# A change to a kernel

A Trainium2 kernel in raw Bass. Each change is traced through the code before it is run; then its result is given, and at the end why.

## The inputs

From the reference program:

~~~python
kernel_name = 'mk_rec_standalone_d1_rec_r8_4a066f'
_drawn_inputs = setup_inputs
def setup_inputs(seed: int=0):
    np.random.seed(seed)
    _w = jnp.asarray
    def _rec_inputs():
        import jax
        import jax.numpy as jnp
        _rk = jax.random.key(seed)
        r_x = -0.000292821 + 1.00034 * jax.random.normal(jax.random.fold_in(_rk, 1), (2048, 1024), jnp.float32)
        r_user_indices = jax.random.randint(jax.random.fold_in(_rk, 2), (2048,), 1, 9999, jnp.int32)
        r_item_indices = jax.random.randint(jax.random.fold_in(_rk, 3), (2048,), 2, 9994, jnp.int32)
        return (r_x, r_user_indices, r_item_indices)
    r_x, r_user_indices, r_item_indices = _rec_inputs()
    def _L0_rec_setup():
        import jax, jax.numpy as jnp
        import numpy as np
        IN_F = 1024
        OUT_F = 1024
        R = 16
        NUM_USERS = 1250
        NUM_ITEMS = 1250
        BATCH = 512
        SCALING = 32.0 / 16.0
        key = jax.random.key(seed)
        ks = jax.random.split(key, 9)
        return {'x': jax.random.normal(ks[0], (BATCH, IN_F), dtype=jnp.float32), 'user_indices': jax.random.randint(ks[1], (BATCH,), 0, NUM_USERS, dtype=jnp.int32), 'item_indices': jax.random.randint(ks[2], (BATCH,), 0, NUM_ITEMS, dtype=jnp.int32), 'W_base': jax.random.normal(ks[3], (OUT_F, IN_F), dtype=jnp.float32) * 0.02, 'b_base': jax.random.normal(ks[4], (OUT_F,), dtype=jnp.float32) * 0.02, 'A': jax.random.normal(ks[5], (R, IN_F), dtype=jnp.float32) * 0.02, 'B_user': jax.random.normal(ks[6], (NUM_USERS, OUT_F, R), dtype=jnp.float32) * 0.02, 'B_item': jax.random.normal(ks[7], (NUM_ITEMS, OUT_F, R), dtype=jnp.float32) * 0.02, 'W_common': jax.random.normal(ks[8], (OUT_F, R), dtype=jnp.float32) * 0.02}
    _L0_rec_all = _L0_rec_setup()
    _L0_rec_in = {k: v for k, v in _L0_rec_all.items() if k in ('W_base', 'b_base', 'A', 'B_user', 'B_item', 'W_common')}
    del _L0_rec_all
    return {'r_x': r_x, 'r_user_indices': r_user_indices, 'r_item_indices': r_item_indices, 'L0_rec_W_base': _L0_rec_in['W_base'], 'L0_rec_b_base': _L0_rec_in['b_base'], 'L0_rec_A': _L0_rec_in['A'], 'L0_rec_B_user': _L0_rec_in['B_user'], 'L0_rec_B_item': _L0_rec_in['B_item'], 'L0_rec_W_common': _L0_rec_in['W_common']}
def setup_inputs(seed=0):
    import zlib
    import numpy as np
    out = dict(_drawn_inputs(seed))
    spreads = {}
    factors = {}
    for name, (base, spread) in spreads.items():
        noise = np.random.default_rng([zlib.crc32(name.encode()), seed]).standard_normal(out[name].shape)
        drawn = base * np.exp(spread * noise) if base else spread * noise
        out[name] = jnp.asarray(drawn.astype(out[name].dtype))
    for name, factor in factors.items():
        out[name] = (out[name] * factor).astype(out[name].dtype)
    return out
~~~

## The kernel

This version passes the check below. Parts that the changes do not touch are left out, as marked.

~~~python
from contextlib import ExitStack
import concourse.bass as bass
from concourse import mybir
P = 128
BATCH, IN_F, OUT_F, R = 2048, 1024, 1024, 16
ROWS = 1250
TABLES = 2
KC = IN_F // P
BANK = 512
HALVES = OUT_F // BANK
TILES = BATCH // P
COLS = TILES * TABLES
UT = 2
UNITS = TILES // UT
US = UT * P
RING = 4
LOW_RING = 3
AFTER = 4
PIECES0 = 4
PIECES = 2
WIDE = 6
SETS = 6
ADDED = 4
SETC = 6
ACC_OF = (0, 1, 2, 0, 1, 2)
ACCS = 3
RB = 2
CHUNKS = R // RB
CHUNK = RB * OUT_F
SLOTS = 3
TABLE_CHUNKS = TABLES * ROWS * CHUNKS
ABSENT = float(1 << 19)
INFO = 2 + 2 * R
MAINS = 3
BLOCKS = 8
LEFT = 32
BIAS_LO, BIAS_HI = R, R + 1
NLT = UT * P + P
TURNS_A = ("at0", "at1", "lt0", "at2", "lt1", "lt2", "at3", "lt3", "at4", "lt4", "at5", "lt5", "at6", "lt6", "at7", "lt7")
TURNS_B = ("rank", "rows0", "rows1", "a0", "a1", "a2", "ent0", "ent1", "a3", "a4", "a5", "ent2", "ent3", "a6", "ent4",
           "a7", "ent5")
def cols_of(s):
    if s < ADDED:
        return [((s // TABLES) * WIDE + j, s % TABLES) for j in range(WIDE)]
    t0 = (ADDED // TABLES) * WIDE + (s - ADDED) * UT
    return [(t0 + j // TABLES, j % TABLES) for j in range(UT * TABLES)]
def select_base(s):
    return cols_of(s)[0][0] * P
def pieces_of(u):
    return PIECES0 if u == 0 else PIECES
def piece_no(u, h):
    return h if u == 0 else PIECES0 + (u - 1) * PIECES + h
def rec_kernel(nc, idx, x_t, w_t, a_t, bias, common_t, table, out):
    f32, f32r, i32, bf16 = mybir.dt.float32, mybir.dt.float32r, mybir.dt.int32, mybir.dt.bfloat16
    ALU, ACT, AX = mybir.AluOpType, mybir.ActivationFunctionType, mybir.AxisListType
    table_chunks = table.rearrange("n (c k) -> (n c) k", c=CHUNKS)
    ctx = ExitStack()
    with ctx:
        def sb(name, shape, dt=f32):
            return ctx.enter_context(nc.sbuf_tensor(name, shape, dt))
        def two(name, shape):
            size = 4
            for n in shape[1:]:
                size *= n
            at, _ = nc.bump_sbuf(size)
            return (nc.alloc_sbuf_tensor_at(name + "_raw", shape, f32, offset=at),
                    nc.alloc_sbuf_tensor_at(name, shape, f32r, offset=at))
        def pb(name, shape):
            return ctx.enter_context(nc.psum_tensor(name, shape, f32))
        def sem(name):
            return ctx.enter_context(nc.semaphore(name))
# ... lines 72 to 77 left out
        rows = sb("rows", [P, SLOTS, CHUNK])
# ... lines 79 to 144 left out
        CONSTS = 10
# ... lines 146 to 149 left out
        bank_b_filled, bank_b_taken = sem("bank_b_filled"), sem("bank_b_taken")
# ... lines 151 to 154 left out
        tile_done = sem("tile_done")
# ... lines 156 to 158 left out
        def x_piece(buf, u, h):
            n = KC // pieces_of(u)
            return buf[:, u % RING, h * n:(h + 1) * n, :]
        def turn_a(name):
            return TURNS_A.index(name)
        def turn_b(name):
            return TURNS_B.index(name)
        def stored_by(t):
            return 16 * (t // 2 + 1)
# ... lines 168 to 170 left out
        def _(sp):
            def load_x(u, h):
                if u >= RING:
                    sp.wait_ge(tile_done, UT * (u - RING + 1))
                n = KC // pieces_of(u) * US
                at = u * KC * US + h * n
                done = x0_loaded[h] if u == 0 else x_loaded[u % RING][h]
                sp.dma_start(x_piece(x_raw, u, h), x_t[:, at:at + n].rearrange("p (k b) -> p k b", b=US)).then_inc(done, 16)
            def load_w(k):
                sp.dma_start(w_raw[:, k, :], w_t[:, k, :]).then_inc(w_loaded[k], 16)
            def store(t):
                sp.wait_ge(evacuated, t + 1)
                sp.dma_start(out[t * P:(t + 1) * P, :], out_sb[:, t % 2, :]).then_inc(stored[t % 2], 16)
# ... lines 184 to 211 left out
                for bias_row in (BIAS_LO, BIAS_HI):
                    at = q * LEFT + bias_row
                    sp.dma_start(left_raw[at:at + 1, :], bias[:, o]).then_inc(left_loaded, 16)
            load_x(3, 0)
            load_x(3, 1)
            for u in range(UNITS):
                if u > 0:
                    store(UT * u - 1)
                if 1 <= u and u + RING - 1 < UNITS:
                    load_x(u + RING - 1, 0)
                    load_x(u + RING - 1, 1)
                store(UT * u)
            t = TILES - 1
            for half in range(HALVES):
                o = slice(half * BANK, (half + 1) * BANK)
                sp.wait_ge(evacuated, t + 1 + half)
                sp.dma_start(out[t * P:(t + 1) * P, o], out_sb[:, t % 2, o]).then_inc(stored[t % 2], 16)
            for i in range(2):
                sp.wait_ge(stored[i], stores[i])
        @block.gpsimd
        def _(pool):
# ... lines 233 to 240 left out
            pool.iota(position[:, :, :], pattern=[[0, SETS], [P, SETC]], base=0, channel_multiplier=1,
                      allow_small_or_imprecise_dtypes=True).then_inc(consts_ready, 1)
            pool.iota(sample[:, :], pattern=[[P, TILES]], base=0, channel_multiplier=1,
                      allow_small_or_imprecise_dtypes=True).then_inc(consts_ready, 1)
            pool.iota(count[:, :], pattern=[[1, US]], base=1, channel_multiplier=0,
                      allow_small_or_imprecise_dtypes=True).then_inc(consts_ready, 1)
            pool.iota(chunk_no[:, :], pattern=[[1, CHUNKS]], base=0, channel_multiplier=0,
                      allow_small_or_imprecise_dtypes=True).then_inc(consts_ready, 1)
            pool.affine_select(out=ident[:, :], in_=ones_f[:, :], compare_op=ALU.is_equal, fill=0.0, base=0,
                               pattern=[[1, P]], channel_multiplier=-1).then_inc(consts_ready, 1)
# ... lines 251 to 257 left out
            for q in range(UT * HALVES):
                pool.memset(minus[q * LEFT:q * LEFT + BIAS_HI, :], -1.0).then_inc(cleared, 1)
            def gather(s, chunks):
                pool.wait_ge(fetch_ready, s + 1)
                for c in chunks:
                    n = s * CHUNKS + c
                    if n >= SLOTS:
                        pool.wait_ge(rows_used, n - SLOTS + 1)
                    pool.indirect_dma_start(
                        out=rows[:, n % SLOTS, :], out_offset=None, in_=table_chunks,
                        in_offset=bass.IndirectOffsetOnAxis(ap=fetch[:, s, c:c + 1], axis=0),
                        bounds_check=TABLE_CHUNKS - 1, oob_is_err=False).then_inc(gathered[n % SLOTS], 16)
            def add_to_out(s):
                pool.wait_ge(rows_used, (s + 1) * CHUNKS)
                pool.wait_ge(bank_b_taken, turn_b(f"rows{s}" if s < 2 else f"ent{s}") + 1)
                t = cols_of(s)[-1][0]
                pool.wait_ge(stored[t % 2], stored_by(t))
                pool.wait_ge(stored[(t - 1) % 2], stored_by(t - 1))
                if s >= 1:
                    pool.wait_ge(added, 16 * s)
                pool.indirect_dma_start(
                    out=out, out_offset=bass.IndirectOffsetOnAxis(ap=to_row[:, s:s + 1], axis=0),
                    in_=acc[:, ACC_OF[s], :], in_offset=None, compute_op=ALU.add).then_inc(added, 16)
            pool.wait_ge(w_loaded[KC - 1], 16)
            gather(0, range(0, CHUNKS))
            gather(1, range(0, CHUNKS))
            gather(2, range(0, 5))
            add_to_out(0)
            gather(2, range(5, CHUNKS))
            add_to_out(1)
            gather(3, range(0, CHUNKS))
            gather(4, range(0, CHUNKS))
            gather(5, range(0, 1))
            add_to_out(2)
            gather(5, range(1, 4))
            add_to_out(3)
            gather(5, range(4, CHUNKS))
            pool.wait_ge(longest_ready, 1)
            pool.wait_ge(added, 16 * ADDED)
            for i in range(2):
                pool.wait_ge(stored[i], stores[i])
            last_chunk = pool.to_reg(TABLE_CHUNKS - 1)
            with pool.If(pool.value_load(longest_i[0:1, 0:1], min_val=0, max_val=SETC * P) > P):
                pool.sem_inc(over_turn, 1)
                with pool.Fori(0, TILES) as t:
                    pool.wait_ge(over_ready, t + 1)
                    pool.sem_inc(over_cleared, 1)
                    for n in range(TABLES * CHUNKS):
# ... lines 306 to 308 left out
                        pool.indirect_dma_start(
                            out=rows[:, n % 2, :], out_offset=None, in_=table_chunks,
                            in_offset=bass.IndirectOffsetOnAxis(
                                ap=over_fetch[:, n // CHUNKS, n % CHUNKS:n % CHUNKS + 1], axis=0),
                            bounds_check=last_chunk, oob_is_err=False).then_inc(over_gathered[n % 2], 16)
                    pool.wait_ge(over_used, (t + 1) * (TABLES * CHUNKS))
                    pool.sem_inc(over_cleared, 1)
# ... lines 316 to 319 left out
        def _(act):
            def make_x_hi(u, h):
                if u == 0:
                    act.wait_ge(x0_loaded[h], 16)
                else:
                    act.wait_ge(x_loaded[u % RING][h], 16 * (u // RING + (u % RING > 0)))
                act.activation(x_piece(x_hi, u, h), x_piece(x_raw, u, h), ACT.Copy).then_inc(x_hi_done, 1)
            def make_w_hi(k):
                act.wait_ge(w_loaded[k], 16)
                act.activation(w_hi[:, k, :], w_raw[:, k, :], ACT.Copy).then_inc(w_hi_done, 1)
            def copy_at(u):
                act.wait_ge(bank_a_filled, turn_a(f"at{u}") + 1)
                if u >= 1:
                    act.wait_ge(bank_b_filled, turn_b(f"a{u - 1}") + 1)
                act.activation(at_sb[:, :], at_ps, ACT.Copy).then_inc(bank_a_taken, 1)
            def spread_a(u):
                act.wait_ge(a_split_ready, 2 * (u + 1))
                if u == 0:
                    act.wait_ge(cleared, 5)
                if u >= 2:
                    act.wait_ge(bank_a_filled, turn_a(f"lt{u - 2}") + 1)
                split = a_split[:, u % 2, :, :].bitcast(f32)
                act.activation(low[:, u % 2, :, 4 * R:6 * R], split, ACT.Copy).then_inc(common_spread, 1)
                act.activation(left[:, u % 2, :, :, 0:R], split[:, :, 0:R].unsqueeze(2).broadcast_to([P, UT, 2, R]),
                               ACT.Copy).then_inc(common_spread, 1)
            def copy_low(u):
                act.wait_ge(bank_a_filled, turn_a(f"lt{u}") + 1)
                act.activation(low_t[:, u % LOW_RING, :], low_ps, ACT.Copy).then_inc(bank_a_taken, 1)
            def evacuate(t):
                act.wait_ge(tile_done, t + 1)
                if t >= 2:
                    act.wait_ge(stored[t % 2], 16 * (t // 2))
                if t < TILES - 1:
                    act.activation(out_sb[:, t % 2, :], main_ps[t % MAINS][:, :], ACT.Copy).then_inc(evacuated, 1)
                else:
                    for half in range(HALVES):
                        o = slice(half * BANK, (half + 1) * BANK)
                        act.wait_ge(tile_done, t + 1 + half)
                        act.activation(out_sb[:, t % 2, o], main_ps[t % MAINS][:, o], ACT.Copy).then_inc(evacuated, 1)
            def make_acc_hi(s):
                act.wait_ge(rows_used, (s + 1) * CHUNKS)
                act.wait_ge(tile_done, UT * (AFTER + 1))
                act.activation(acc_hi[s - ADDED], acc[:, ACC_OF[s], :], ACT.Copy).then_inc(acc_hi_done, 1)
            make_x_hi(0, 0)
# ... lines 364 to 369 left out
            make_w_hi(2)
            make_x_hi(0, 3)
            make_w_hi(3)
            make_w_hi(4)
            make_x_hi(1, 0)
            make_x_hi(1, 1)
            copy_at(0)
            make_w_hi(5)
            spread_a(0)
            copy_at(1)
            make_w_hi(6)
            make_x_hi(2, 0)
            make_x_hi(2, 1)
            copy_low(0)
            spread_a(1)
            make_w_hi(7)
            act.wait_ge(last_loaded, 16 * BLOCKS)
            act.activation(last_w[:, :], last_raw, ACT.Copy).then_inc(shared_hi, 1)
            act.wait_ge(left_loaded, 16 * 3 * UT * HALVES)
            act.activation(left_w[:, :], left_raw, ACT.Copy).then_inc(shared_hi, 1)
            copy_at(2)
            act.wait_ge(shared_lo, 2)
            evacuate(0)
            evacuate(1)
            copy_low(1)
            spread_a(2)
            make_x_hi(3, 0)
            make_x_hi(3, 1)
            copy_low(2)
            copy_at(3)
            evacuate(2)
            spread_a(3)
            make_x_hi(4, 0)
            make_x_hi(4, 1)
            evacuate(3)
            copy_low(3)
            copy_at(4)
            spread_a(4)
            evacuate(4)
            copy_low(4)
            make_x_hi(5, 0)
            make_x_hi(5, 1)
            copy_at(5)
            spread_a(5)
            evacuate(5)
            copy_low(5)
            make_x_hi(6, 0)
            make_x_hi(6, 1)
            evacuate(6)
            copy_at(6)
            spread_a(6)
            evacuate(7)
            copy_low(6)
            make_x_hi(7, 0)
            make_x_hi(7, 1)
            evacuate(8)
            copy_at(7)
            spread_a(7)
            evacuate(9)
            copy_low(7)
            evacuate(10)
            evacuate(11)
            make_acc_hi(4)
            evacuate(12)
            evacuate(13)
            make_acc_hi(5)
            evacuate(14)
            evacuate(15)
        @block.vector
        def _(dve):
            steps = [0]
            def link(ins):
                steps[0] += 1
                ins.then_inc(dve_step, 1)
                dve.wait_ge(dve_step, steps[0])
            def make_x_lo(u, h):
                dve.wait_ge(x_hi_done, piece_no(u, h) + 1)
                dve.tensor_tensor(x_piece(x_lo, u, h), x_piece(x_raw, u, h), x_piece(x_hi, u, h).bitcast(f32),
                                  ALU.subtract).then_inc(x_lo_done, 1)
            def make_w_lo(k):
                dve.wait_ge(w_hi_done, k + 1)
                dve.tensor_tensor(w_lo[:, k, :], w_raw[:, k, :], w_hi[:, k, :].bitcast(f32),
                                  ALU.subtract).then_inc(w_lo_done, 1)
            def make_onehot(s):
                if s >= 2:
                    dve.wait_ge(bank_b_filled, turn_b(f"ent{s - 2}") + 1)
                n = len(cols_of(s))
                dve.tensor_tensor(onehot[:, s % 2, 0:n, :], count[:, 0:P].unsqueeze(1).broadcast_to([P, n, P]),
                                  place[:, s, 0:n].unsqueeze(2).broadcast_to([P, n, P]),
                                  ALU.is_equal).then_inc(onehot_ready, 1)
            def take_rows(s):
                n = SLOTS if s == 0 else 0
                if n:
                    dve.tensor_scalar(fetch[:, s, 0:n], chunk_no[:, 0:n], entry_ps[:, 1:2], float(TABLE_CHUNKS - 1),
                                      ALU.add, ALU.min)
                dve.tensor_scalar(fetch[:, s, n:CHUNKS], chunk_no[:, n:CHUNKS], entry_ps[:, 1:2], None,
                                  ALU.add).then_inc(fetch_ready, 1)
                if s < ADDED:
                    return dve.tensor_copy(to_row[:, s:s + 1], entry_ps[:, 0:1])
                return dve.tensor_scalar(entry_sample[:, s - ADDED:s - ADDED + 1], entry_ps[:, 0:1],
                                         float(1 - select_base(s)), None, ALU.add)
            def take_rows_alone(s):
                dve.wait_ge(bank_b_filled, turn_b(f"rows{s}") + 1)
                take_rows(s).then_inc(bank_b_taken, 1)
            def take_entries(s):
                dve.wait_ge(bank_b_filled, turn_b(f"ent{s}") + 1)
                if s >= 2:
                    take_rows(s)
                dve.tensor_reduce(a_entry[:, s, :], entry_ps[:, 2:INFO].rearrange("p (h r) -> p r h", h=2),
                                  axis=AX.X, op=ALU.add).then_inc(bank_b_taken, 1)
                dve.wait_ge(bank_b_taken, turn_b(f"ent{s}") + 1)
                if s >= ADDED:
                    dve.tensor_scalar(select[:, s - ADDED, :], count[:, :], entry_sample[:, s - ADDED:s - ADDED + 1], None,
                                      ALU.is_equal).then_inc(select_ready, 1)
            def take_a(u):
                t0, t1 = UT * u, UT * (u + 1)
                dve.wait_ge(bank_b_filled, turn_b(f"a{u}") + 1)
                dve.tensor_reduce(a_all[:, t0:t1, :], a_ps.rearrange("p t (h r) -> p t r h", h=2), axis=AX.X,
                                  op=ALU.add).then_inc(bank_b_taken, 1)
                dve.wait_ge(bank_b_taken, turn_b(f"a{u}") + 1)
                if u >= 2:
                    dve.wait_ge(common_spread, 2 * (u - 1))
                split = a_split[:, u % 2, :, :]
                dve.tensor_copy(split[:, :, 0:R], a_all[:, t0:t1, :]).then_inc(a_split_ready, 1)
                dve.wait_ge(a_split_ready, 2 * u + 1)
                dve.tensor_tensor(split[:, :, R:2 * R], a_all[:, t0:t1, :], split[:, :, 0:R].bitcast(f32),
                                  ALU.subtract).then_inc(a_split_ready, 1)
                dve.wait_ge(a_split_ready, 2 * (u + 1))
                split = split.bitcast(f32)
                def both(mask, n):
                    mask = mask[:, t0 * TABLES:t1 * TABLES].rearrange("p (t b) -> p t b", b=TABLES)
                    return mask.unsqueeze(3).broadcast_to([P, UT, TABLES, n])
                dve.tensor_tensor(info[:, t0:t1, :, 2:INFO], split.unsqueeze(2).broadcast_to([P, UT, TABLES, 2 * R]),
                                  both(in_mask, 2 * R), ALU.mult).then_inc(info_ready, 1)
                if u >= 2:
                    dve.wait_ge(bank_a_filled, turn_a(f"lt{u - 2}") + 1)
                dve.tensor_tensor(low[:, u % 2, :, 0:4 * R].rearrange("p t (b r) -> p t b r", b=TABLES),
                                  split.unsqueeze(2).broadcast_to([P, UT, TABLES, 2 * R]),
                                  both(last_mask, 2 * R), ALU.mult).then_inc(low_ready, 1)
                dve.tensor_tensor(low[:, u % 2, :, 6 * R:8 * R].rearrange("p t (b r) -> p t b r", b=TABLES),
                                  split[:, :, 0:R].unsqueeze(2).broadcast_to([P, UT, TABLES, R]),
                                  both(last_mask, R), ALU.mult).then_inc(low_ready, 1)
            def multiply_rows(to, rows_r, a_r, start):
                if start:
                    return dve.tensor_scalar(to, rows_r, a_r, None, ALU.mult)
                return dve.scalar_tensor_tensor(to, rows_r, a_r, to, ALU.mult, ALU.add)
            def row_products(s, chunks):
                to = acc[:, ACC_OF[s], :]
                for c in chunks:
                    n = s * CHUNKS + c
                    if c == 0 and s >= ACCS:
                        dve.wait_ge(added, 16 * (s - ACCS + 1))
                    dve.wait_ge(gathered[n % SLOTS], 16 * (n // SLOTS + 1))
                    for j in range(RB):
                        r = c * RB + j
                        ins = multiply_rows(to, rows[:, n % SLOTS, j * OUT_F:(j + 1) * OUT_F], a_entry[:, s, r:r + 1], r == 0)
                        if j < RB - 1:
                            link(ins)
                    ins.then_inc(rows_used, 1)
                    dve.wait_ge(rows_used, n + 1)
            def make_acc_lo(s):
                dve.wait_ge(acc_hi_done, s - ADDED + 1)
                dve.tensor_tensor(acc_lo[:, ACC_OF[s], :], acc[:, ACC_OF[s], :], acc_hi[s - ADDED].bitcast(f32),
                                  ALU.subtract).then_inc(acc_lo_done, 1)
# ... lines 534 to 556 left out
            make_w_lo(0)
            dve.wait_ge(bank_b_filled, turn_b("rank") + 1)
            rank, in_all = rank_ps[:, :, 0:SETC], rank_ps[:, :, SETC]
            link(dve.scalar_tensor_tensor(spare[:, :, :], rank, -2.0, position[:, :, :], ALU.mult, ALU.add))
            link(dve.tensor_tensor(spare[:, :, :], spare[:, :, :], in_all.unsqueeze(2).broadcast_to([P, SETS, SETC]), ALU.add))
            link(dve.tensor_tensor(spare[:, :, :], spare[:, :, :], out_set[:, :, :], ALU.mult))
            dve.tensor_copy(total[:, :], in_all)
            dve.scalar_tensor_tensor(place[:, :, :], rank, 1.0, spare[:, :, :], ALU.add, ALU.add).then_inc(bank_b_taken, 1)
            dve.wait_ge(bank_b_taken, turn_b("rank") + 1)
            make_x_lo(0, 1)
            make_w_lo(1)
            make_onehot(0)
            dve.wait_ge(a_hi_done, 1)
            dve.scalar_tensor_tensor(a_hl[:, :, R:2 * R], a_raw[:, :, :], 2.0, a_hl[:, :, 0:R].bitcast(f32),
                                     ALU.mult, ALU.subtract).then_inc(a_lo_done, 1)
            make_x_lo(0, 2)
            make_w_lo(2)
            make_x_lo(0, 3)
            make_w_lo(3)
            make_onehot(1)
            make_w_lo(4)
            make_x_lo(1, 0)
            make_x_lo(1, 1)
            take_rows_alone(0)
            make_w_lo(5)
            take_rows_alone(1)
            take_a(0)
            make_w_lo(6)
            make_x_lo(2, 0)
            take_a(1)
            make_x_lo(2, 1)
            make_w_lo(7)
            dve.wait_ge(shared_hi, 1)
            dve.tensor_tensor(last_w[6 * R:8 * R, :], last_raw[6 * R:8 * R, :], last_w[6 * R:8 * R, :].bitcast(f32),
                              ALU.subtract).then_inc(shared_lo, 1)
            dve.wait_ge(shared_hi, 2)
            dve.wait_ge(cleared, 9)
            dve.scalar_tensor_tensor(left_w[:, :], left_w[:, :].bitcast(f32), minus[:, 0:1], left_raw,
                                     ALU.mult, ALU.add).then_inc(shared_lo, 1)
            take_a(2)
            take_entries(0)
            make_x_lo(3, 0)
            make_x_lo(3, 1)
            row_products(0, range(0, 1))
            take_entries(1)
            row_products(0, range(1, 3))
            make_onehot(2)
            take_a(3)
            row_products(0, range(3, 4))
            make_x_lo(4, 0)
            row_products(0, range(4, 5))
            make_x_lo(4, 1)
            row_products(0, range(5, CHUNKS))
            take_a(4)
            row_products(1, range(0, 1))
            make_x_lo(5, 0)
            row_products(1, range(1, 2))
            make_x_lo(5, 1)
            row_products(1, range(2, 4))
            make_onehot(3)
            take_a(5)
            row_products(1, range(4, 7))
            take_entries(2)
            row_products(1, range(7, CHUNKS))
            take_entries(3)
            make_onehot(4)
            row_products(2, range(0, 2))
            make_x_lo(6, 0)
            row_products(2, range(2, 3))
            make_x_lo(6, 1)
            row_products(2, range(3, 5))
            take_a(6)
            row_products(2, range(5, CHUNKS))
            take_entries(4)
            make_onehot(5)
            row_products(3, range(0, 2))
            make_x_lo(7, 0)
            row_products(3, range(2, 3))
            make_x_lo(7, 1)
            row_products(3, range(3, 6))
            take_a(7)
            row_products(3, range(6, CHUNKS))
            row_products(4, range(0, 2))
            take_entries(5)
            row_products(4, range(2, CHUNKS))
            row_products(5, range(0, 1))
            make_acc_lo(4)
            row_products(5, range(1, CHUNKS))
            make_acc_lo(5)
            link(dve.tensor_reduce(longest[:, :], total[:, :], axis=AX.X, op=ALU.max))
            dve.tensor_copy(longest_i[:, :], longest[:, :]).then_inc(longest_ready, 1)
            dve.wait_ge(longest_ready, 1)
            with dve.If(dve.value_load(longest_i[0:1, 0:1], min_val=0, max_val=SETC * P) > P):
                dve.wait_ge(tile_done, UT * (AFTER + 2))
                link(dve.tensor_scalar(over_set[:, :, :], place[:, :, :], float(P), None, ALU.is_gt))
                link(dve.tensor_tensor(over_set[:, :, :], over_set[:, :, :], in_set[:, :, :], ALU.mult))
# ... lines 653 to 666 left out
                    def turn_link(ins, n):
                        ins.then_inc(dve_step, 1)
                        dve.wait_ge(dve_step, t * per_turn + (before + n))
# ... lines 670 to 689 left out
        def _(pe):
            def wait_x_lo(u):
                pe.wait_ge(x_lo_done, piece_no(u, pieces_of(u) - 1) + 1)
            def my_bank_a(name):
                if turn_a(name):
                    pe.wait_ge(bank_a_taken, turn_a(name))
            def my_bank_b(name):
                if turn_b(name):
                    pe.wait_ge(bank_b_taken, turn_b(name))
            def rank_samples():
                pe.wait_ge(consts_ready, CONSTS)
# ... lines 701 to 704 left out
                pe.matmul(rank_ps[:, :, 0:SETC], below[:, :], in_set[:, :, :], start=False, stop=True,
                          skip_group_check=True).then_inc(bank_b_filled, 1)
            def rank_a(u):
                wait_x_lo(u)
                my_bank_a(f"at{u}")
                for k in range(KC):
                    pe.matmul(at_ps, a_hl[:, k, :], x_hi[:, u % RING, k, :], start=(k == 0), stop=False)
                    done = pe.matmul(at_ps[0:R, :], a_hl[:, k, 0:R], x_lo[:, u % RING, k, :], start=False,
                                     stop=(k == KC - 1))
                done.then_inc(bank_a_filled, 1)
            def turn_at(u):
                pe.wait_ge(bank_a_taken, turn_a(f"at{u}") + 1)
                my_bank_b(f"a{u}")
                for j in range(UT):
                    done = pe.transpose(a_ps[:, j, :], at_sb[:, j * P:(j + 1) * P], ident[0:2 * R, 0:2 * R])
                done.then_inc(bank_b_filled, 1)
            def pack(s, name, lo, hi):
                pe.wait_ge(onehot_ready, s + 1)
                my_bank_b(name)
                for c, (t, tab) in enumerate(cols_of(s)):
                    done = pe.matmul(entry_ps[:, lo:hi], onehot[:, s % 2, c, :], info[:, t, tab, lo:hi], start=(c == 0),
                                     stop=(c == len(cols_of(s)) - 1))
                done.then_inc(bank_b_filled, 1)
            def pack_rows(s):
                pack(s, f"rows{s}", 0, 2)
            def pack_entries(s):
                pe.wait_ge(info_ready, cols_of(s)[-1][0] // UT + 1)
                pack(s, f"ent{s}", 2 if s < 2 else 0, INFO)
            def turn_low(u):
                pe.wait_ge(low_ready, 2 * (u + 1))
                pe.wait_ge(common_spread, 2 * (u + 1))
                my_bank_a(f"lt{u}")
                for j in range(UT):
                    pe.transpose(low_ps[:, j * P:(j + 1) * P], low[:, u % 2, j, :], ident[:, :])
                done = pe.transpose(low_ps[:, UT * P:NLT], left[:, u % 2, :, :, :].rearrange("p t c r -> p (t c r)"),
                                    ident[:, :])
                done.then_inc(bank_a_filled, 1)
            def main(t, half):
                return main_ps[t % MAINS][:, half * BANK:(half + 1) * BANK]
            def base_step(t, half, k, start=False, stop=False):
                u, j = divmod(t, UT)
                x, o = slice(j * P, (j + 1) * P), slice(half * BANK, (half + 1) * BANK)
                to = main(t, half)
                pe.matmul(to, x_hi[:, u % RING, k, x], w_hi[:, k, o], start=start, stop=False)
                pe.matmul(to, x_hi[:, u % RING, k, x], w_lo[:, k, o], start=False, stop=False)
                return pe.matmul(to, x_lo[:, u % RING, k, x], w_hi[:, k, o], start=False, stop=stop)
            def base(t, ks, start=False, halves=range(HALVES), stop=True):
                u, j = divmod(t, UT)
                if 0 in ks:
                    wait_x_lo(u)
                    if t >= MAINS:
                        pe.wait_ge(evacuated, t - MAINS + 1)
                for k in ks:
                    for half in halves:
                        done = base_step(t, half, k, start and k == 0, stop and k == KC - 1)
                return done
            def first_tiles(k):
                h = k // (KC // PIECES0)
                o = [slice(half * BANK, (half + 1) * BANK) for half in range(HALVES)]
                x = [slice(j * P, (j + 1) * P) for j in range(UT)]
                pe.wait_ge(x_hi_done, h + 1)
                pe.wait_ge(w_hi_done, k + 1)
                for t in range(UT):
                    for half in range(HALVES):
                        pe.matmul(main(t, half), x_hi[:, 0, k, x[t]], w_hi[:, k, o[half]], start=(k == 0), stop=False)
                pe.wait_ge(x_lo_done, h + 1)
                for t in range(UT):
                    for half in range(HALVES):
                        pe.matmul(main(t, half), x_lo[:, 0, k, x[t]], w_hi[:, k, o[half]], start=False, stop=False)
                pe.wait_ge(w_lo_done, k + 1)
                for t in range(UT):
                    for half in range(HALVES):
                        pe.matmul(main(t, half), x_hi[:, 0, k, x[t]], w_lo[:, k, o[half]], start=False, stop=False)
            def left_of(u, starts, stop=False):
                pe.wait_ge(shared_lo, 2)
                pe.wait_ge(bank_a_taken, turn_a(f"lt{u}") + 1)
                for j in range(UT):
                    if UT * u + j >= MAINS:
                        pe.wait_ge(evacuated, UT * u + j - MAINS + 1)
                for j in range(UT):
                    for half in range(HALVES):
                        q = slice((j * HALVES + half) * LEFT, (j * HALVES + half + 1) * LEFT)
                        pe.matmul(main(UT * u + j, half), low_t[q, u % LOW_RING, UT * P:NLT], left_w[q, :], start=starts[j],
                                  stop=stop)
            def last_of(t, stop=False):
                u, j = divmod(t, UT)
                for half in range(HALVES):
                    done = pe.matmul(main(t, half), low_t[:, u % LOW_RING, j * P:(j + 1) * P],
                                     last_w[:, half * BANK:(half + 1) * BANK], start=False, stop=stop)
                return done
# ... lines 795 to 801 left out
                return pe.matmul(main(t, half), select[:, s - ADDED, x], acc_lo[:, ACC_OF[s], o], start=False, stop=True)
            rank_samples()
            for k in range(4):
                first_tiles(k)
            pack_rows(0)
            first_tiles(4)
            pe.wait_ge(a_lo_done, 1)
            rank_a(0)
            pack_rows(1)
            first_tiles(5)
            turn_at(0)
            rank_a(1)
            first_tiles(6)
            turn_at(1)
            turn_low(0)
            first_tiles(7)
            left_of(0, (False, False))
            last_of(0, stop=True).then_inc(tile_done, 1)
            last_of(1, stop=True).then_inc(tile_done, 1)
            base(2, range(0, 1), start=True)
            rank_a(2)
            base(2, range(1, 2))
            turn_at(2)
            turn_low(1)
            base(2, range(2, 4))
            pack_entries(0)
            base(2, range(4, 5))
            turn_low(2)
            base(2, range(5, 6))
            pack_entries(1)
            base(2, range(6, KC), stop=False)
            left_of(1, (False, True))
            last_of(2, stop=True).then_inc(tile_done, 1)
            last_of(3)
            base(3, range(0, 2))
            rank_a(3)
            base(3, range(2, 4))
            turn_at(3)
            base(3, range(4, KC)).then_inc(tile_done, 1)
            for u in range(2, UNITS):
                t0, t1 = UT * u, UT * u + 1
                chosen = t0 >= (ADDED // TABLES) * WIDE
                left_of(u, (True, True))
                last_of(t0)
                last_of(t1)
                base(t0, range(0, 1))
                if u == 2:
                    turn_low(3)
                    base(t0, range(1, 2))
                    rank_a(4)
                    base(t0, range(2, 4))
                    turn_at(4)
                    base(t0, range(4, KC)).then_inc(tile_done, 1)
                elif u == 3:
                    turn_low(5)
                    base(t0, range(1, 2))
                    pack_entries(2)
                    base(t0, range(2, 5))
                    pack_entries(3)
                    base(t0, range(5, KC)).then_inc(tile_done, 1)
                elif u in (4, 5):
                    base(t0, range(1, 2))
                    turn_low(u + 2)
                    base(t0, range(2, 4))
                    pack_entries(u)
                    base(t0, range(4, KC)).then_inc(tile_done, 1)
                else:
                    base(t0, range(1, KC), stop=not chosen)
                if u == 2:
                    base(t1, range(0, 2))
                    turn_low(4)
                    rank_a(5)
                    base(t1, range(2, 5))
                    turn_at(5)
                    base(t1, range(5, KC)).then_inc(tile_done, 1)
                elif u in (3, 4):
                    base(t1, range(0, 2))
                    rank_a(u + 3)
                    base(t1, range(2, 4))
                    turn_at(u + 3)
                    base(t1, range(4, KC)).then_inc(tile_done, 1)
                elif u == 5:
                    base(t1, range(0, KC)).then_inc(tile_done, 1)
                else:
                    base(t1, range(0, KC), halves=range(0, 1), stop=False)
                    for half in range(HALVES):
                        done = selected(t0, half)
                    done.then_inc(tile_done, 1)
                    if u < UNITS - 1:
                        base(t1, range(0, KC), halves=range(1, HALVES), stop=False)
                        for half in range(HALVES):
                            done = selected(t1, half)
                        done.then_inc(tile_done, 1)
                    else:
                        selected(t1, 0).then_inc(tile_done, 1)
                        base(t1, range(0, KC), halves=range(1, HALVES), stop=False)
                        selected(t1, 1).then_inc(tile_done, 1)
def kernel(**inputs):
    import numpy as np
# ... lines 901 to 917 left out
    args = [nc.dram_tensor(k, v.shape, mybir.dt.from_np(v.dtype), kind="ExternalInput").ap() for k, v in arrays.items()]
    args.append(nc.dram_tensor("out", (BATCH, OUT_F), mybir.dt.float32, kind="ExternalOutput").ap())
# ... lines 920 to 922 left out
~~~

## The check

Each version is built for the chip and then run in the instruction-level simulator with its race detector on. The run must end, and the outputs must be finite and agree with the reference within bounds. A version can fail by a data race, a semaphore race, a deadlock, NaN or inf, wrong values, a read of memory that it has not written, or a refusal by the build. The simulator fills memory that was never written with NaN and refuses most reads of bytes that still belong to an earlier tile.

## Change 1, to the kernel above

~~~diff
--- before.py
+++ after.py
@@ -37,8 +37,9 @@
 BIAS_LO, BIAS_HI = R, R + 1
 NLT = UT * P + P
 TURNS_A = ("at0", "at1", "lt0", "at2", "lt1", "lt2", "at3", "lt3", "at4", "lt4", "at5", "lt5", "at6", "lt6", "at7", "lt7")
-TURNS_B = ("rank", "rows0", "rows1", "a0", "a1", "a2", "ent0", "ent1", "a3", "a4", "a5", "ent2", "ent3", "a6", "ent4",
-           "a7", "ent5")
+TURNS_B = ("rank", "rows0", "rows1", "a0", "a1", "a2", "ent0", "ent1", "a3", "a4", "rows2", "a5", "ent2", "ent3", "a6",
+           "ent4", "a7", "ent5")
+ROWS_FIRST = 3
 def cols_of(s):
     if s < ADDED:
         return [((s // TABLES) * WIDE + j, s % TABLES) for j in range(WIDE)]
@@ -215,11 +216,11 @@
             load_x(3, 0)
             load_x(3, 1)
             for u in range(UNITS):
-                if u > 0:
-                    store(UT * u - 1)
                 if 1 <= u and u + RING - 1 < UNITS:
                     load_x(u + RING - 1, 0)
                     load_x(u + RING - 1, 1)
+                if u > 0:
+                    store(UT * u - 1)
                 store(UT * u)
             t = TILES - 1
             for half in range(HALVES):
@@ -269,7 +270,7 @@
                         bounds_check=TABLE_CHUNKS - 1, oob_is_err=False).then_inc(gathered[n % SLOTS], 16)
             def add_to_out(s):
                 pool.wait_ge(rows_used, (s + 1) * CHUNKS)
-                pool.wait_ge(bank_b_taken, turn_b(f"rows{s}" if s < 2 else f"ent{s}") + 1)
+                pool.wait_ge(bank_b_taken, turn_b(f"rows{s}" if s < ROWS_FIRST else f"ent{s}") + 1)
                 t = cols_of(s)[-1][0]
                 pool.wait_ge(stored[t % 2], stored_by(t))
                 pool.wait_ge(stored[(t - 1) % 2], stored_by(t - 1))
@@ -281,17 +282,18 @@
             pool.wait_ge(w_loaded[KC - 1], 16)
             gather(0, range(0, CHUNKS))
             gather(1, range(0, CHUNKS))
-            gather(2, range(0, 5))
+            gather(2, range(0, 2))
             add_to_out(0)
-            gather(2, range(5, CHUNKS))
+            gather(2, range(2, 3))
             add_to_out(1)
+            gather(2, range(3, CHUNKS))
             gather(3, range(0, CHUNKS))
             gather(4, range(0, CHUNKS))
             gather(5, range(0, 1))
             add_to_out(2)
-            gather(5, range(1, 4))
+            gather(5, range(1, 3))
             add_to_out(3)
-            gather(5, range(4, CHUNKS))
+            gather(5, range(3, CHUNKS))
             pool.wait_ge(longest_ready, 1)
             pool.wait_ge(added, 16 * ADDED)
             for i in range(2):
@@ -373,64 +375,64 @@
             make_w_hi(4)
             make_x_hi(1, 0)
             make_x_hi(1, 1)
-            copy_at(0)
             make_w_hi(5)
-            spread_a(0)
-            copy_at(1)
             make_w_hi(6)
             make_x_hi(2, 0)
             make_x_hi(2, 1)
-            copy_low(0)
-            spread_a(1)
             make_w_hi(7)
+            copy_at(0)
             act.wait_ge(last_loaded, 16 * BLOCKS)
             act.activation(last_w[:, :], last_raw, ACT.Copy).then_inc(shared_hi, 1)
             act.wait_ge(left_loaded, 16 * 3 * UT * HALVES)
             act.activation(left_w[:, :], left_raw, ACT.Copy).then_inc(shared_hi, 1)
+            spread_a(0)
+            copy_at(1)
+            copy_low(0)
+            spread_a(1)
+            make_x_hi(3, 0)
+            make_x_hi(3, 1)
             copy_at(2)
             act.wait_ge(shared_lo, 2)
             evacuate(0)
             evacuate(1)
             copy_low(1)
             spread_a(2)
-            make_x_hi(3, 0)
-            make_x_hi(3, 1)
             copy_low(2)
-            copy_at(3)
-            evacuate(2)
-            spread_a(3)
             make_x_hi(4, 0)
             make_x_hi(4, 1)
+            evacuate(2)
+            copy_at(3)
+            spread_a(3)
             evacuate(3)
             copy_low(3)
             copy_at(4)
+            make_x_hi(5, 0)
+            make_x_hi(5, 1)
             spread_a(4)
             evacuate(4)
             copy_low(4)
-            make_x_hi(5, 0)
-            make_x_hi(5, 1)
             copy_at(5)
+            evacuate(5)
             spread_a(5)
-            evacuate(5)
             copy_low(5)
             make_x_hi(6, 0)
             make_x_hi(6, 1)
             evacuate(6)
             copy_at(6)
+            evacuate(7)
             spread_a(6)
-            evacuate(7)
             copy_low(6)
             make_x_hi(7, 0)
             make_x_hi(7, 1)
             evacuate(8)
             copy_at(7)
+            evacuate(9)
             spread_a(7)
-            evacuate(9)
             copy_low(7)
             evacuate(10)
             evacuate(11)
+            evacuate(12)
             make_acc_hi(4)
-            evacuate(12)
             evacuate(13)
             make_acc_hi(5)
             evacuate(14)
@@ -473,7 +475,7 @@
                 take_rows(s).then_inc(bank_b_taken, 1)
             def take_entries(s):
                 dve.wait_ge(bank_b_filled, turn_b(f"ent{s}") + 1)
-                if s >= 2:
+                if s >= ROWS_FIRST:
                     take_rows(s)
                 dve.tensor_reduce(a_entry[:, s, :], entry_ps[:, 2:INFO].rearrange("p (h r) -> p r h", h=2),
                                   axis=AX.X, op=ALU.add).then_inc(bank_b_taken, 1)
@@ -565,7 +567,6 @@
             dve.wait_ge(bank_b_taken, turn_b("rank") + 1)
             make_x_lo(0, 1)
             make_w_lo(1)
-            make_onehot(0)
             dve.wait_ge(a_hi_done, 1)
             dve.scalar_tensor_tensor(a_hl[:, :, R:2 * R], a_raw[:, :, :], 2.0, a_hl[:, :, 0:R].bitcast(f32),
                                      ALU.mult, ALU.subtract).then_inc(a_lo_done, 1)
@@ -573,19 +574,19 @@
             make_w_lo(2)
             make_x_lo(0, 3)
             make_w_lo(3)
-            make_onehot(1)
+            make_onehot(0)
             make_w_lo(4)
             make_x_lo(1, 0)
             make_x_lo(1, 1)
+            make_w_lo(5)
             take_rows_alone(0)
-            make_w_lo(5)
+            make_w_lo(6)
+            make_onehot(1)
+            make_x_lo(2, 0)
+            make_x_lo(2, 1)
+            make_w_lo(7)
             take_rows_alone(1)
             take_a(0)
-            make_w_lo(6)
-            make_x_lo(2, 0)
-            take_a(1)
-            make_x_lo(2, 1)
-            make_w_lo(7)
             dve.wait_ge(shared_hi, 1)
             dve.tensor_tensor(last_w[6 * R:8 * R, :], last_raw[6 * R:8 * R, :], last_w[6 * R:8 * R, :].bitcast(f32),
                               ALU.subtract).then_inc(shared_lo, 1)
@@ -593,55 +594,62 @@
             dve.wait_ge(cleared, 9)
             dve.scalar_tensor_tensor(left_w[:, :], left_w[:, :].bitcast(f32), minus[:, 0:1], left_raw,
                                      ALU.mult, ALU.add).then_inc(shared_lo, 1)
+            take_a(1)
+            make_x_lo(3, 0)
+            make_x_lo(3, 1)
             take_a(2)
             take_entries(0)
-            make_x_lo(3, 0)
-            make_x_lo(3, 1)
-            row_products(0, range(0, 1))
+            row_products(0, range(0, 2))
             take_entries(1)
-            row_products(0, range(1, 3))
-            make_onehot(2)
-            take_a(3)
-            row_products(0, range(3, 4))
+            row_products(0, range(2, 4))
             make_x_lo(4, 0)
             row_products(0, range(4, 5))
             make_x_lo(4, 1)
-            row_products(0, range(5, CHUNKS))
+            row_products(0, range(5, 6))
+            take_a(3)
+            row_products(0, range(6, 7))
+            make_onehot(2)
+            row_products(0, range(7, CHUNKS))
+            row_products(1, range(0, 3))
             take_a(4)
-            row_products(1, range(0, 1))
+            row_products(1, range(3, 4))
             make_x_lo(5, 0)
-            row_products(1, range(1, 2))
             make_x_lo(5, 1)
-            row_products(1, range(2, 4))
+            row_products(1, range(4, 5))
+            take_rows_alone(2)
             make_onehot(3)
+            row_products(1, range(5, 7))
             take_a(5)
-            row_products(1, range(4, 7))
+            row_products(1, range(7, CHUNKS))
             take_entries(2)
-            row_products(1, range(7, CHUNKS))
+            row_products(2, range(0, 3))
             take_entries(3)
+            row_products(2, range(3, 4))
+            make_x_lo(6, 0)
+            row_products(2, range(4, 5))
+            make_x_lo(6, 1)
+            row_products(2, range(5, 6))
             make_onehot(4)
-            row_products(2, range(0, 2))
-            make_x_lo(6, 0)
-            row_products(2, range(2, 3))
-            make_x_lo(6, 1)
-            row_products(2, range(3, 5))
+            row_products(2, range(6, CHUNKS))
+            row_products(3, range(0, 1))
             take_a(6)
-            row_products(2, range(5, CHUNKS))
+            row_products(3, range(1, 3))
             take_entries(4)
+            row_products(3, range(3, 4))
+            make_x_lo(7, 0)
+            row_products(3, range(4, 5))
+            make_x_lo(7, 1)
+            row_products(3, range(5, 6))
             make_onehot(5)
-            row_products(3, range(0, 2))
-            make_x_lo(7, 0)
-            row_products(3, range(2, 3))
-            make_x_lo(7, 1)
-            row_products(3, range(3, 6))
+            row_products(3, range(6, CHUNKS))
+            row_products(4, range(0, 1))
             take_a(7)
-            row_products(3, range(6, CHUNKS))
-            row_products(4, range(0, 2))
+            row_products(4, range(1, 3))
             take_entries(5)
-            row_products(4, range(2, CHUNKS))
-            row_products(5, range(0, 1))
+            row_products(4, range(3, CHUNKS))
+            row_products(5, range(0, 2))
             make_acc_lo(4)
-            row_products(5, range(1, CHUNKS))
+            row_products(5, range(2, CHUNKS))
             make_acc_lo(5)
             link(dve.tensor_reduce(longest[:, :], total[:, :], axis=AX.X, op=ALU.max))
             dve.tensor_copy(longest_i[:, :], longest[:, :]).then_inc(longest_ready, 1)
@@ -729,7 +737,7 @@
                 pack(s, f"rows{s}", 0, 2)
             def pack_entries(s):
                 pe.wait_ge(info_ready, cols_of(s)[-1][0] // UT + 1)
-                pack(s, f"ent{s}", 2 if s < 2 else 0, INFO)
+                pack(s, f"ent{s}", 2 if s < ROWS_FIRST else 0, INFO)
             def turn_low(u):
                 pe.wait_ge(low_ready, 2 * (u + 1))
                 pe.wait_ge(common_spread, 2 * (u + 1))
@@ -805,31 +813,30 @@
                 first_tiles(k)
             pack_rows(0)
             first_tiles(4)
+            first_tiles(5)
             pe.wait_ge(a_lo_done, 1)
             rank_a(0)
             pack_rows(1)
-            first_tiles(5)
+            first_tiles(6)
             turn_at(0)
             rank_a(1)
-            first_tiles(6)
+            first_tiles(7)
             turn_at(1)
             turn_low(0)
-            first_tiles(7)
+            base(2, range(0, 1), start=True)
+            rank_a(2)
             left_of(0, (False, False))
             last_of(0, stop=True).then_inc(tile_done, 1)
             last_of(1, stop=True).then_inc(tile_done, 1)
-            base(2, range(0, 1), start=True)
-            rank_a(2)
-            base(2, range(1, 2))
             turn_at(2)
             turn_low(1)
-            base(2, range(2, 4))
+            base(2, range(1, 3))
             pack_entries(0)
+            base(2, range(3, 4))
+            turn_low(2)
             base(2, range(4, 5))
-            turn_low(2)
-            base(2, range(5, 6))
             pack_entries(1)
-            base(2, range(6, KC), stop=False)
+            base(2, range(5, KC), stop=False)
             left_of(1, (False, True))
             last_of(2, stop=True).then_inc(tile_done, 1)
             last_of(3)
@@ -847,41 +854,48 @@
                 base(t0, range(0, 1))
                 if u == 2:
                     turn_low(3)
-                    base(t0, range(1, 2))
+                    base(t0, range(1, 3))
                     rank_a(4)
-                    base(t0, range(2, 4))
+                    base(t0, range(3, 5))
                     turn_at(4)
+                    base(t0, range(5, 7))
+                    pack_rows(2)
+                    base(t0, range(7, KC)).then_inc(tile_done, 1)
+                elif u == 3:
+                    pack_entries(2)
+                    base(t0, range(1, 3))
+                    turn_low(5)
+                    base(t0, range(3, 4))
+                    pack_entries(3)
                     base(t0, range(4, KC)).then_inc(tile_done, 1)
-                elif u == 3:
-                    turn_low(5)
-                    base(t0, range(1, 2))
-                    pack_entries(2)
-                    base(t0, range(2, 5))
-                    pack_entries(3)
-                    base(t0, range(5, KC)).then_inc(tile_done, 1)
                 elif u in (4, 5):
-                    base(t0, range(1, 2))
-                    turn_low(u + 2)
-                    base(t0, range(2, 4))
+                    turn_at(u + 2)
+                    base(t0, range(1, 6))
                     pack_entries(u)
-                    base(t0, range(4, KC)).then_inc(tile_done, 1)
+                    base(t0, range(6, KC)).then_inc(tile_done, 1)
                 else:
                     base(t0, range(1, KC), stop=not chosen)
                 if u == 2:
                     base(t1, range(0, 2))
                     turn_low(4)
+                    base(t1, range(2, 4))
                     rank_a(5)
-                    base(t1, range(2, 5))
+                    base(t1, range(4, 6))
                     turn_at(5)
-                    base(t1, range(5, KC)).then_inc(tile_done, 1)
+                    base(t1, range(6, KC)).then_inc(tile_done, 1)
                 elif u in (3, 4):
-                    base(t1, range(0, 2))
+                    if u == 4:
+                        base(t1, range(0, 1))
+                        turn_low(6)
+                        base(t1, range(1, 6))
+                    else:
+                        base(t1, range(0, 6))
                     rank_a(u + 3)
-                    base(t1, range(2, 4))
-                    turn_at(u + 3)
-                    base(t1, range(4, KC)).then_inc(tile_done, 1)
+                    base(t1, range(6, KC)).then_inc(tile_done, 1)
                 elif u == 5:
-                    base(t1, range(0, KC)).then_inc(tile_done, 1)
+                    base(t1, range(0, 1))
+                    turn_low(7)
+                    base(t1, range(1, KC)).then_inc(tile_done, 1)
                 else:
                     base(t1, range(0, KC), halves=range(0, 1), stop=False)
                     for half in range(HALVES):
~~~

### Trace

1. Hunks in order.
- TURNS_B gains "rows2" between "a4" and "a5"; ROWS_FIRST = 3. Touches bank B and the semaphores bank_b_filled and bank_b_taken.
- sp: load_x of unit u+3 moves ahead of store(2u-1).
- pool: add_to_out picks the rows turn for s < 3; gathers of sets 2 and 5 are split at other chunks.
- act: copy_at, spread_a, copy_low, make_x_hi, evacuate and the shared copies are reordered.
- dve: take_entries skips take_rows for s = 2; take_rows_alone(2) is new; the sequence is reordered.
- pe: pack_entries starts at column 2 for s < 3; pack_rows(2) is new; the sequence is reordered.

2. Bank B order. Turns: rank 0, rows0 1, rows1 2, a0 3, a1 4, a2 5, ent0 6, ent1 7, a3 8, a4 9, rows2 10, a5 11, ent2 12, ent3 13, a6 14, ent4 15, a7 16, ent5 17.
PE fills: rank, pack_rows(0), pack_rows(1), turn_at 0, 1, 2, pack_entries 0, 1, turn_at(3) in tile 3, turn_at(4) and pack_rows(2) in u=2 t0, turn_at(5) in u=2 t1, pack_entries 2 and 3 in u=3 t0, u=4 t0 turn_at(6) then pack_entries(4), u=5 turn_at(7) then pack_entries(5). This is the list.
DVE takes: rank, rows0, rows1, a0, a1, a2, ent0, ent1, a3, a4, rows2, a5, ent2, ent3, a6, ent4, a7, ent5. This is the list too.

3. Bank A order is at0, at1, lt0, at2, lt1, lt2, at3, lt3, at4, lt4, at5, lt5, at6, lt6, at7, lt7.
PE: rank_a 0, 1, turn_low(0), rank_a(2), turn_low 1, 2, rank_a(3), turn_low(3), rank_a(4), turn_low(4), rank_a(5), turn_low(5) in u=3 t0, rank_a(6) in u=3 t1, turn_low(6) in u=4 t1 before rank_a(7), turn_low(7) in u=5 t1. Matches.
ACT: at0, at1, low0, at2, low1, low2, at3, low3, at4, low4, at5, low5, at6, low6, at7, low7. Matches.

4. Piece counters. x_hi_done and x_lo_done count in piece order: ACT makes x 0,1,2,3,...7 in order; DVE makes 0,1,2,3,4,5,6,7 in order. Weights are also in order on both. onehot order is 0 to 5 on DVE; info order is 0 to 7. acc_hi is 4 then 5.

5. Does rows2 data reach set 2? pack_rows(2) writes entry_ps columns 0:2, needs onehot_ready 3. take_rows_alone(2) writes fetch[:,2,:], to_row[:,2:3]; fetch_ready is 3 when the pool's gather(2) waits for s+1 = 3. info[:, t, tab, 0:2] for set 2 (tiles 6 to 11, cols_of(2): s//2 = 1) must be written before pack_rows(2). Those columns were left to rank-time code in the omitted part, as for rows0, rows1, which run before any take_a; the writer of columns 0:2 for tiles 6 to 11 is in omitted lines. take_a writes only 2:INFO, so columns 0:2 come from there for every set, before the rank wait or in its neighbourhood; make_onehot(0)'s wait covers DVE order for all tiles if it was one write.
take_entries(2) reads only entry_ps 2:INFO. pack_entries(2) then writes 2:INFO; consistent. add_to_out(2) waits turn rows2 + 1 = 11, the increment attached to to_row's tensor_copy. Closed.

6. make_onehot(2) waits ent0 (turn 6+1); it reuses onehot slot 0. Is onehot slot 0 last read by pack_entries(0)? Yes, and DVE's make_onehot(2) comes after take_entries(0). make_onehot(3) waits ent1, fine. pack_rows(2) reads slot 0, pack_entries(2) reads slot 0; make_onehot(4) waits ent2 filled = 13, issued after take_entries(2). make_onehot(5) waits ent3, after take_entries(3). make_onehot(1) uses slot 1, free.

7. Deadlock walk, startup. PE: first_tiles 0..3 need w_lo 4 and x_lo pieces. DVE supplies make_x_lo(0,0..3), make_w_lo(0..3), then onehot(0): pack_rows(0) goes. first_tiles(4) and (5) need w_lo 4 and 5: DVE has make_w_lo(4), x_lo(1,*), make_w_lo(5), then take_rows_alone(0). Good. rank_a(0) needs a_lo. pack_rows(1) needs onehot(1) and rows0 taken: DVE rows0, w_lo 6, onehot(1). first_tiles(6) needs w_lo 6. ACT delivers w_hi 5, 6, x_hi(2,*), w_hi 7 without waiting on bank A, then copy_at(0).
turn_at(0) needs at0 copied (ACT: bank_a_filled 1) and rows1 taken: DVE x_lo(2), w_lo(7), rows1. OK. take_a(0) needs a0 filled.

8. ACT next: last_w and left_w copies wait loads only; the SP loads of these precede load_x(3). Then spread_a(0) needs a_split_ready 2 from take_a(0). copy_at(1) needs at1 filled (rank_a(1), after turn_at(0)) and a0 filled. PE first_tiles(7) needs w_lo 7: done. turn_at(1) needs at1 copied. DVE after take_a(0): shared_hi 1, 2: satisfied since ACT passed those before spread_a(0); cleared 9 from pool. take_a(1) needs turn_at(1). turn_low(0) needs low_ready 2, spread 2, at1 taken. ACT copy_low(0) needs lt0 filled. spread_a(1) follows take_a(1). Then x_hi(3): needs x_loaded[3], unguarded. copy_at(2) needs rank_a(2): PE base(2, 0) needs x_lo(1), done, and t=2 < MAINS; rank_a(2) needs x_lo(2) and lt0 taken; supplied. DVE x_lo(3,*) needs x_hi(3), which ACT issues before copy_at(2). Good.

9. PE: left_of(0) needs shared_lo 2 and lt0 taken 3; tile_done 1, 2 follow. turn_at(2) needs at2 copied: ACT copy_at(2) waits a1 filled, true. DVE take_a(2) waits a2, and u>=2 common_spread 2 (u=0), and low slot via lt0. turn_low(1): low_ready 4, spread 4 (spread_a(1)), at2 taken. pack_entries(0) needs info for tile 5 = u 2: info_ready 3, from take_a(2). ACT: evacuate 0, 1, copy_low(1), spread_a(2) (waits lt0), copy_low(2). turn_low(2) needs spread 6: spread_a(2) precedes copy_low(2). Good.
pack_entries(1) needs ent0 taken: DVE take_entries(0), next row_products(0, 0:2), which need gathers, independent of PE. Then take_entries(1).

10. The x ring. load_x(4) waits tile_done 2, at u=1 now before store(1). store(1) waits evacuated 2. Tile_done 2 does not need x(4). load_x(5) at u=2 waits tile_done 4 and is ahead of store(3), but after store(2) of u=1. At u=3: load_x(6), waiting tile_done 6, now precedes store(5); store(4) has been issued. Tile 5 done (count 6) may need evacuation of tiles before it: base(5) waits evacuated 3; evacuate(t) waits stored[t%2] of t-2. evacuate(4) needs stored of tile 2, evacuate(5) of 3. At u=3's load, stores through 4 are out: 0; u=1: 1, 2; u=2: 3, 4. Tile 5 done needs evacuate(2), which needs stored tile 0. Fine. At u=4, load_x(7) waits tile_done 8; stores through 6 issued; tile 7 needs evacuated 5. Fine.
x_hi(4) overwrites ring slot 0 after tile_done 2 through the load; rank_a(0) precedes it on PE, fine. rank_a(4), in tile 4, needs x(4). For x_hi(4): ACT does it before evacuate(2); its load waits tile_done 2 only. x_hi(5) is after copy_at(4), load waiting tile_done 4: copy_at(4) needs rank_a(4) in tile 4, after tile_done 4. Fine. x_hi(6) waits tile_done 6, after copy_low(5), whose turn_low(5) lies in tile 6. Fine. x_hi(7) waits tile_done 8 after copy_low(6), turn_low(6) in tile 9. Fine.

11. DVE against these. make_x_lo(4) sits after row_products(0, 2:4), before take_a(3): x_hi(4) does not need a3. PE meanwhile reaches rank_a(3) in tile 3 with x_lo(3) done. ACT before x_hi(4) needs copy_low(2), which needs turn_low(2); supplied. evacuate(2) needs tile_done 3, which needs ent1's pack (ent0 taken). Fine. take_a(3) then. copy_at(3) waits a2 filled.
make_onehot(2) is after take_a(3). take_a(4): turn_at(4) in tile 4 needs a3 taken, at4 copied. ACT before copy_at(4): spread_a(3) needs take_a(3) (done), evacuate(3) needs tile_done 4, copy_low(3) needs turn_low(3). Left_of(2) needs lt2 taken and evacuated 2 and 3 for tiles 4, 5: evacuate(2) at ACT precedes copy_at(3), so fine. rank_a(4) needs lt3 taken.
make_x_lo(5) follows take_a(4) and needs x_hi(5), after copy_at(4). Then take_rows_alone(2): pack_rows(2) needs onehot(2) and a4 taken. No cycle: rank_a(5) comes later.

12. Pool against DVE and the slots. row_products(1) needs gathers of set 1, fetched under fetch_ready 2. Gather n waits rows_used n-2. The pool does gather(2, 0:2), n = 16, 17, waiting rows_used 15; it waits fetch_ready 3 first, from take_rows_alone(2), which DVE issues after row_products(1, 4:5), n = 8..12, all gathered already. Good. add_to_out(0) waits rows_used 8 and stores of tiles 5 and 4 (cols_of(0) ends at tile 5). Does DVE progress wait on it? row_products(3) starts with added 16. Before it DVE still needs from the pool only the gathers of row_products(2), n = 16..23. So row_products(2, 3:4) needs gather 19, after add_to_out(1): needs stored tiles 4 and 5.

13. Do stores 4, 5 depend on DVE past row_products(2, 0:3)? Store 5 needs evacuate(5), tile_done 6: tile 5 holds turn_low(4), rank_a(5), turn_at(5), needing a4, rows2 taken, x_lo(5). ACT before evacuate(5): spread_a(4), evacuate(4), copy_low(4), copy_at(5). SP: store(5) at u=3 follows load_x(6), needing tile_done 6. take_a(5) precedes. Nothing from set 2 products is needed. take_entries(3) before n=19 needs pack_entries(3) in tile 6: base(6) needs evacuated 4, onehot(3), info of tile 11 = u 5, take_a(5). turn_low(5) between needs spread_a(5) on ACT after evacuate(5), and left_of(3) needs lt3 taken, evacuated 5 for tile 7 and 4 for tile 6: evacuate(4), needing stored 2. OK.

14. add_to_out(2) waits stores of tiles 11 and 10 and rows_used 24; it stands after gather(5, 0:1), n=40, which needs rows_used 38. DVE then has n=38, 39 and 40 available. add_to_out(2) needs evacuate(11), tile_done 12: PE through tile 11, needing ent4, a7, ent5 packs and low7. But DVE's take_a(7) follows row_products(4, 0:1) and take_entries(5) follows n=34; both precede n=38. make_x_lo(7) is in row_products(3). PE pack_entries(5) needs a7 taken, onehot(5). Good. row_products(5, 0:1), n=40, waits added 48 (s=5: 16*3): add_to_out(2), and row_products(4, 0) waits added 32: add_to_out(1), already early. Row_products(3, 0) waits 16.
n=41, 42 are gathered after add_to_out(2), before add_to_out(3), which needs rows_used 32 and the same stores. DVE row_products(5, 0:2) uses 40, 41, then make_acc_lo(4) needs acc_hi 1: ACT make_acc_hi(4) now follows evacuate(12). Does tile 12 need acc_lo(4)?

15. In u=6, base(12), base(13) half 0, then selected(t0, half), printed last line multiplies select by acc_lo; tile 12 finishes with set 4's corrected rows. cols_of(4) starts at tile 12: t0 = 1*... (ADDED//TABLES)*WIDE = 2*6 = 12, so tiles 12 and 13 take set 4. selected ends `acc_lo[:, ACC_OF[s], o]`, with stop=True, and the tile_done increment for tile 12 is on selected(12, 1). So tile_done 13 needs acc_lo(4), which needs acc_hi(4).

16. ACT now runs `evacuate(12)` before `make_acc_hi(4)`. evacuate(12) waits tile_done 13, whose matmul uses acc_hi[0] and acc_lo(4). The waits inside selected are left out, but if they exist as for any produced operand, PE waits acc_hi_done/acc_lo_done 1; ACT is in evacuate(12) waiting tile_done 13; DVE's make_acc_lo(4) waits acc_hi_done 1. Correction check on the old order: make_acc_hi(4) came before evacuate(12), and for set 5 make_acc_hi(5) comes before evacuate(14), the first tile of set 5. The new diff keeps that for set 5 and breaks it for set 4.
Could tile_done 13 come from another increment? Count: tiles 0..11 give 12 and the thirteenth is `done.then_inc(tile_done, 1)` after selected(12, *). None other. Without a wait in selected the printed matmul would read acc_lo unordered, but make_acc_lo(4)'s printed increment acc_lo_done exists for just that reader.

17. Weighing. Bank turns, ring, gathers and rows2 close. The circle PE selected(12) to DVE acc_lo(4) to ACT acc_hi(4) to ACT evacuate(12) to PE tile_done 13 holds on every schedule. The forecast is a hang; the waits in selected are unprinted, so a small doubt remains.

Verdict before the run: it deadlocks (chance of passing: 4 in 100).

### Result

The version deadlocked.

~~~text
DeadlockException: Deadlock detected!
simulate(): machine quiescent with 12 timeline(s) still parked — deadlock:
  Core 0: ACT waits for PE, PE waits for DVE, DVE waits for ACT.
  The program has branches, so an instruction said to be still to come may never run.
  Core 0: ACT is stuck at I-692 (EventSemaphore, just before kernel.py:355): tile_done (Sem159) is 12 and must be >= 13. PE I-2533 (Matmult, kernel.py:810) would add 1, but comes 4 instructions after I-2528, where PE is stuck; 4 more instructions would add to it.
  Core 0: PE is stuck at I-2528 (Matmult, kernel.py:809): acc_lo_done (Sem157) is 0 and must be >= 1. DVE I-1158 (TensorTensor, kernel.py:534) would add 1, but DVE is stuck at it; 1 more instruction would add to it.
  Core 0: DVE is stuck at I-1158 (TensorTensor, kernel.py:534): acc_hi_done (Sem143) is 0 and must be >= 1. ACT I-696 (Activation, kernel.py:364) would add 1, but comes 3 instructions after I-692, where ACT is stuck; 1 more instruction would add to it.
  Core 0: SP is stuck at I-140 (DMACopy, kernel.py:184
~~~

## Trying a fix

Step 16 found this circle: ACT at `evacuate(12)` with tile_done 12 of 13, PE with acc_lo_done 0 of 1, DVE with acc_hi_done 0 of 1. The message breaks off at SP. `make_acc_hi(4)` must precede `evacuate(12)`; `make_acc_hi(5)` already precedes `evacuate(14)`.

~~~diff
--- before.py
+++ after.py
@@ -432,6 +432,6 @@
             evacuate(10)
             evacuate(11)
+            make_acc_hi(4)
             evacuate(12)
-            make_acc_hi(4)
             evacuate(13)
             make_acc_hi(5)
~~~

`make_acc_hi(4)` needs rows_used 40 and tile_done 10. Chunks 32 to 39 are gathered before `add_to_out(2)`, and that call needs only the stores of tiles 10 and 11, evacuated earlier. DVE then passes chunks 40 and 41 and reaches `make_acc_lo(4)`, which frees tile 12. No count changes. The remaining risk is a race hidden behind the hang, or wrong values, such as from `pack_rows(2)` reading columns whose writer is unprinted; it seems small. Chance of passing: 90 in 100.

The patched version passed the check.

The run confirms that the one swap lets every stream finish with right values; it was not run on a chip. It adds no order beyond the original's and gives up only that swap. The forecast's "that call needs only the stores of tiles 10 and 11" is false: `add_to_out(2)` also waits for `rows_used` 24, the `rows2` turn (`bank_b_taken` 11) and `added` 32. Its doubt about `pack_rows(2)` rested on left-out lines.

## Why change 1 failed

The deciding rule comes from the code and the message: a wait at the head of one in-order stream must not need an increment that depends on a later step of that stream. Before the change, ACT issued `make_acc_hi(4)` ahead of `evacuate(12)`. A chip would hang too (not run): the Trainium skill's page on debugging hangs names an unsatisfiable set of semaphore waits as a usual cause.

The trace in hindsight. Steps 15 and 16 decided it and hold.

Step 16 rested on left-out lines for the waits inside `selected` and kept them conditional; the message settles that PE does wait for `acc_lo_done`. Step 5 left it to omitted lines to write columns 0:2 of `info` for tiles 6 to 11 early enough; the patched version, which keeps `pack_rows(2)`, supports that in the simulator. Step 5 also leans on "make_onehot(0)'s wait", but the printed `make_onehot` waits only for `s >= 2`; the wait that PE makes for it is the one for `onehot_ready` in `pack`.

Step 12 placed the first hold-up of DVE behind the stores of tiles 4 and 5 too late, at chunk 19. Chunk 18, inside `row_products(2, range(0, 3))`, is already gathered after `add_to_out(0)`, which waits for those stores. Step 13's finding that the stores need nothing from set 2's products covers this chunk too. The trace named no second fault, and the run showed none: the reordered turns, ring loads and gathers all remain in the patched version.

To carry over. When a reorder moves a consumer's wait on one engine ahead of that engine's own producing step, follow the awaited count back through the other engines (here `tile_done` to `acc_lo_done` to `acc_hi_done`) and see whether it returns to the step just pushed later. Check the first user of each produced buffer separately: here set 5 kept its order and only set 4 lost it.
